# A change to a kernel

A Trainium2 kernel in raw Bass. Each change is traced through the code before it is run; then its result is given, and at the end why.

## The inputs

From the reference program:

~~~python
kernel_name = 'mk_adj_resnorm_d1_adj_r2_a3c173'
_drawn_inputs = setup_inputs
def setup_inputs(seed: int=0):
    np.random.seed(seed)
    _w = jnp.asarray
    def _rec_inputs():
        import jax
        import jax.numpy as jnp
        _gk = jax.random.key(seed)
        x = -0.006082 + 1.001 * jax.random.normal(jax.random.fold_in(_gk, 1), (128, 128, 64), jnp.float32)
        _a = jax.random.bernoulli(jax.random.fold_in(_gk, 2), 0.125, (128, 128, 128))
        _a = jnp.logical_or(_a, jnp.swapaxes(_a, -1, -2))
        _a = jnp.logical_or(_a, jnp.eye(128, dtype=bool))
        _af = _a.astype(jnp.float32)
        _af = _af * jax.random.uniform(jax.random.fold_in(_gk, 3), (128, 128, 128), jnp.float32, 0.05, 4.42607)
        adj = _af
        return (x, adj)
    x, adj = _rec_inputs()
    def _L0_gnn_setup():
        import jax, jax.numpy as jnp
        import numpy as np
        key = jax.random.key(seed)
        ks = jax.random.split(key, 6)
        B, N, F, H, O = (2, 256, 64, 192, 64)
        x = jax.random.normal(ks[0], (B, N, F), dtype=jnp.float32)
        adj = jax.random.normal(ks[1], (B, N, N), dtype=jnp.float32)
        W1 = jax.random.normal(ks[2], (2 * F, H), dtype=jnp.float32) * (1.0 / np.sqrt(2 * F))
        b1 = jax.random.normal(ks[3], (H,), dtype=jnp.float32) * 0.02
        W2 = jax.random.normal(ks[4], (H, O), dtype=jnp.float32) * (1.0 / np.sqrt(H))
        b2 = jax.random.normal(ks[5], (O,), dtype=jnp.float32) * 0.02
        return {'x': x, 'adj': adj, 'W1': W1, 'b1': b1, 'W2': W2, 'b2': b2}
    _L0_gnn_all = _L0_gnn_setup()
    _L0_gnn_in = {k: v for k, v in _L0_gnn_all.items() if k in ('W1', 'b1', 'W2', 'b2')}
    del _L0_gnn_all
    return {'x': x, 'adj': adj, 'L0_gnn_W1': _L0_gnn_in['W1'], 'L0_gnn_b1': _L0_gnn_in['b1'], 'L0_gnn_W2': _L0_gnn_in['W2'], 'L0_gnn_b2': _L0_gnn_in['b2']}
def setup_inputs(seed=0):
    import zlib
    import numpy as np
    out = dict(_drawn_inputs(seed))
    spreads = {}
    factors = {'L0_gnn_b1': 3.864}
    for name, (base, spread) in spreads.items():
        noise = np.random.default_rng([zlib.crc32(name.encode()), seed]).standard_normal(out[name].shape)
        drawn = base * np.exp(spread * noise) if base else spread * noise
        out[name] = jnp.asarray(drawn.astype(out[name].dtype))
    for name, factor in factors.items():
        out[name] = (out[name] * factor).astype(out[name].dtype)
    return out
~~~

## The kernel

This version passes the check below.

~~~python
from contextlib import ExitStack
import concourse.bass as bass
from concourse import mybir
F32 = mybir.dt.float32
F32R = mybir.dt.float32r
BF16 = mybir.dt.bfloat16
I32 = mybir.dt.int32
ALU = mybir.AluOpType
ACT = mybir.ActivationFunctionType
AX = mybir.AxisListType
def wait(engine, semaphore, count):
    if not isinstance(count, int) or count > 0:
        engine.wait_ge(semaphore, count)
def gnn_layer(nc, x, adj, W1, b1, W2, b2, out):
    B, N, F = x.shape
    H = W1.shape[1]
    O = W2.shape[1]
    P = 128
    assert N == P and W1.shape[0] == 2 * F and O == F and B % 2 == 0 and P < H <= P + F
    H2 = H - P
    PER_BANK = 2
    BANKS = 3
    CS = PER_BANK * BANKS
    C = 8
    SLOTS = C * CS
    OC = -(-(N - SLOTS) // CS)
    EPS = 1e-5
    with ExitStack() as ctx:
        def sb(name, shape, dt):
            return ctx.enter_context(nc.sbuf_tensor(name, shape, dt))
        def psum(name, shape, dt):
            return ctx.enter_context(nc.psum_tensor(name, shape, dt))
        def sem(name):
            return ctx.enter_context(nc.semaphore(name))
        ident = sb("ident", [P, P], F32)
        ident_r = sb("ident_r", [P, P], F32R)
        below = sb("below", [P, P], F32)
        below_r = sb("below_r", [P, P], F32R)
        slot_no = sb("slot_no", [P, SLOTS, P], BF16)
        w1a = sb("w1a", [F, H], F32)
        w1b = sb("w1b", [F, H], F32)
        w_uv = sb("w_uv", [F + 1, 2 * H], F32)
        w2_top = sb("w2_top", [P, O], F32)
        w2_low = sb("w2_low", [H2 + 1, O], F32)
        eps = sb("eps", [P, 1], F32)
        adj_in = sb("adj_in", [P, 2, N], F32)
        x_in = sb("x_in", [P, 2, F], F32)
        x_res = sb("x_res", [P, 2, F], F32)
        mask_t = sb("mask_t", [P, N], F32R)
        slot = sb("slot", [P, 2, N], BF16)
        max_deg = sb("max_deg", [1, 2], I32)
        x_t = sb("x_t", [F + 1, N], F32)
        uv = sb("uv", [P, 2 * H], F32)
        uv_r = [sb(f"uv_r{q}", [P, 2, 2 * H + 2], F32R) for q in range(2)]
        relu_u = sb("relu_u", [P, H], F32)
        abs_u = sb("abs_u", [P, 2, H], F32)
        pick_b = sb("pick_b", [P, C, CS * N], BF16)
        pick = [sb(f"pick{q}", [P, C, CS * N], F32R) for q in range(2)]
        part = sb("part", [P, C, H], F32)
        linear0 = sb("linear0", [P, H], F32)
        linear = sb("linear", [P, H], F32)
        acc = [sb(f"acc{q}", [P, H + 1], F32) for q in range(2)]
        over = sb("over", [P, H], F32)
        h_t = sb("h_t", [P, 2 * N], F32)
        z = sb("z", [P, F], F32)
        scrap0 = sb("scrap0", [P, F], F32)
        scrap1 = sb("scrap1", [P, F], F32)
        neg_mean = sb("neg_mean", [P, 1], F32)
        sq_sum = sb("sq_sum", [P, 1], F32)
        std = sb("std", [P, 1], F32)
        rstd = sb("rstd", [P, 1], F32)
        shift = sb("shift", [P, 1], F32)
        y = sb("y", [P, 2, F], F32)
        D = [psum(f"D{i}", [P, BANKS, 512], F32) for i in range(2)]
        pa = psum("pa", [P, 512], F32)
        pv = psum("pv", [P, 512], F32)
        s_w = sem("s_w")
        pool_const = sem("pool_const")
        const = sem("const")
        adj_in_s = [sem("adj_in_s0"), sem("adj_in_s1")]
        x_in_s = [sem("x_in_s0"), sem("x_in_s1")]
        x_res_s = [sem("x_res_s0"), sem("x_res_s1")]
        out_s = [sem("out_s0"), sem("out_s1")]
        adj_t_ready = sem("adj_t_ready")
        x_t_ready = sem("x_t_ready")
        rank_ready = sem("rank_ready")
        uv_ready = sem("uv_ready")
        mv_ready = sem("mv_ready")
        h_t_ready = sem("h_t_ready")
        y_ready = sem("y_ready")
        D_ready = sem("D_ready")
        mask_done = sem("mask_done")
        slot_done = sem("slot_done")
        picked = sem("picked")
        part_done = sem("part_done")
        deg_done = sem("deg_done")
        linear0_done = sem("linear0_done")
        linear_done = sem("linear_done")
        z_done = sem("z_done")
        rstd_done = sem("rstd_done")
        x_t_done = sem("x_t_done")
        uv_done = sem("uv_done")
        high_done = sem("high_done")
        abs_done = sem("abs_done")
        pick_done = sem("pick_done")
        h_t_done = sem("h_t_done")
        mean_done = sem("mean_done")
        sq_done = sem("sq_done")
        std_done = sem("std_done")
        shift_done = sem("shift_done")
        norm_done = sem("norm_done")
        low_done = sem("low_done")
        acc_done = sem("acc_done")
        o_pick = sem("o_pick")
        o_D = sem("o_D")
        o_step = sem("o_step")
        o_acc = sem("o_acc")
        def in_pairs(engine, graph, last=1):
            graph(0, 0)
            graph(1, 1)
            with engine.Fori(1, B // 2 - last) as i:
                graph(2 * i, 0)
                graph(2 * i + 1, 1)
            for b in range(B - 2 * last, B):
                graph(b, b % 2)
        def landed(b, q):
            return 8 * (b - q) + 16
        block = ctx.enter_context(nc.Block())
        @block.sync
        def _(sp):
            sp.dma_start(w1a[:], W1[0:F]).then_inc(s_w, 16)
            sp.dma_start(w1b[:], W1[F:2 * F]).then_inc(s_w, 16)
            sp.dma_start(w_uv[F:F + 1, 0:H], b1.rearrange("(a h) -> a h", a=1)).then_inc(s_w, 16)
            sp.dma_start(w2_top[:], W2[0:P]).then_inc(s_w, 16)
            sp.dma_start(w2_low[0:H2], W2[P:H]).then_inc(s_w, 16)
            sp.dma_start(w2_low[H2:H2 + 1], b2.rearrange("(a o) -> a o", a=1)).then_inc(s_w, 16)
            def load(b, q):
                wait(sp, adj_t_ready, b - 1)
                sp.dma_start(adj_in[:, q], adj[b]).then_inc(adj_in_s[q], 16)
                wait(sp, x_t_ready, b - 1)
                sp.dma_start(x_in[:, q], x[b]).then_inc(x_in_s[q], 16)
            def load_residual(b, q):
                wait(sp, z_done, b - 1)
                sp.dma_start(x_res[:, q], x[b]).then_inc(x_res_s[q], 16)
            def store(b, q):
                sp.wait_ge(norm_done, b + 1)
                sp.dma_start(out[b], y[:, q]).then_inc(out_s[q], 16)
            load(0, 0)
            load(1, 1)
            load_residual(0, 0)
            load(2, 0)
            def graph(b, q):
                if not isinstance(b, int) or b + 3 < B:
                    load(b + 3, 1 - q)
                if not isinstance(b, int) or b + 1 < B:
                    load_residual(b + 1, 1 - q)
                if not isinstance(b, int) or b > 0:
                    store(b - 1, 1 - q)
            in_pairs(sp, graph, last=2)
            store(B - 1, 1)
            for q in range(2):
                sp.wait_ge(out_s[q], 8 * B)
        @block.gpsimd
        def _(pool):
            nc.gpsimd.memset(ident[:], 0.0).then_inc(pool_const, 1)
            nc.gpsimd.memset(below[:], 1.0).then_inc(pool_const, 1)
            nc.gpsimd.memset(eps[:], EPS).then_inc(pool_const, 1)
            for q in range(2):
                nc.gpsimd.memset(uv_r[q][:, :, 2 * H:2 * H + 2].bitcast(F32), 0.0).then_inc(pool_const, 1)
            pool.wait_ge(pool_const, 5)
            for q in range(2):
                nc.gpsimd.memset(uv_r[q][:, 0, 2 * H:2 * H + 1].bitcast(F32), 1.0).then_inc(pool_const, 1)
            nc.gpsimd.affine_select(out=ident[:], in_=ident[:], compare_op=ALU.not_equal, fill=1.0, base=0,
                                    pattern=[[-1, P]], channel_multiplier=1).then_inc(pool_const, 1)
            nc.gpsimd.affine_select(out=below[:], in_=below[:], compare_op=ALU.is_ge, fill=0.0, base=0,
                                    pattern=[[-1, P]], channel_multiplier=1).then_inc(pool_const, 1)
            nc.gpsimd.iota(slot_no[:], [[1, SLOTS], [0, P]], base=1, channel_multiplier=0,
                           allow_small_or_imprecise_dtypes=True).then_inc(pool_const, 1)
            def low(b, q):
                pool.wait_ge(high_done, b + 1)
                nc.gpsimd.tensor_tensor(uv_r[q][:, 1, 0:2 * H], uv[:], uv_r[q][:, 0, 0:2 * H].bitcast(F32),
                                        ALU.subtract).then_inc(low_done, 1)
            def add_part(b, q, c):
                pool.wait_ge(part_done, C * b + c + 1)
                if c == 0:
                    pool.wait_ge(linear_done, b + 1)
                    wait(pool, h_t_ready, b - 1)
                    so_far = linear[:]
                else:
                    pool.wait_ge(acc_done, C * b + c)
                    so_far = acc[q][:, 0:H]
                nc.gpsimd.tensor_tensor(acc[q][:, 0:H], so_far, part[:, c], ALU.add).then_inc(acc_done, 1)
            low(0, 0)
            def graph(b, q):
                add_part(b, q, 0)
                add_part(b, q, 1)
                if not isinstance(b, int) or b + 1 < B:
                    low(b + 1, 1 - q)
                for c in range(2, C):
                    add_part(b, q, c)
            in_pairs(pool, graph)
        @block.scalar
        def _(act):
            def copy_x_t(b):
                act.wait_ge(x_t_ready, b + 1)
                wait(act, uv_ready, b)
                nc.scalar.activation(x_t[0:F, :], pa[0:F, 0:N], ACT.Copy).then_inc(x_t_done, 1)
            def copy_uv(b, q):
                act.wait_ge(uv_ready, b + 1)
                wait(act, low_done, b)
                wait(act, abs_done, b)
                nc.scalar.activation(uv[:], pa[:, 0:2 * H], ACT.Copy).then_inc(uv_done, 1)
                act.wait_ge(uv_done, b + 1)
                wait(act, D_ready, C * (b - 1) + 1)
                nc.scalar.activation(uv_r[q][:, 0, 0:2 * H], uv[:], ACT.Copy).then_inc(high_done, 1)
                wait(act, linear_done, b)
                nc.scalar.activation(relu_u[:], uv[:, 0:H], ACT.Relu)
                wait(act, part_done, C * (b - 1) + 1)
                nc.scalar.activation(abs_u[:, q], uv[:, 0:H], ACT.Abs).then_inc(abs_done, 1)
            def convert(b, q, c):
                act.wait_ge(picked, C * b + c + 1)
                nc.scalar.activation(pick[q][:, c], pick_b[:, c], ACT.Copy).then_inc(pick_done, 1)
            def copy_h_t(b):
                act.wait_ge(h_t_ready, b + 1)
                wait(act, y_ready, b)
                nc.scalar.activation(h_t[:, 0:N], pa[:, 0:N], ACT.Copy)
                nc.scalar.activation(h_t[0:H2 + 1, N:2 * N], pa[0:H2 + 1, N:2 * N], ACT.Copy).then_inc(h_t_done, 1)
            def moments(b):
                act.wait_ge(z_done, b + 1)
                nc.scalar.activation(scrap0[:], z[:], ACT.Copy, scale=-1.0 / F,
                                     accum_out=neg_mean[:]).then_inc(mean_done, 1)
                act.wait_ge(mean_done, b + 1)
                nc.scalar.activation(scrap1[:], z[:], ACT.Square, bias=neg_mean[:],
                                     accum_out=sq_sum[:]).then_inc(sq_done, 1)
                act.wait_ge(sq_done, b + 1)
                nc.scalar.activation(std[:], sq_sum[:], ACT.Sqrt, bias=eps[:], scale=1.0 / F).then_inc(std_done, 1)
            def normalise(b, q):
                act.wait_ge(rstd_done, b + 1)
                nc.scalar.activation(shift[:], neg_mean[:], ACT.Copy, scale=rstd[:]).then_inc(shift_done, 1)
                act.wait_ge(shift_done, b + 1)
                wait(act, out_s[q], landed(b, q) - 16)
                nc.scalar.activation(y[:, q], z[:], ACT.Identity, bias=shift[:],
                                     scale=rstd[:]).then_inc(norm_done, 1)
            act.wait_ge(pool_const, 10)
            copy_x_t(0)
            copy_uv(0, 0)
            for c in range(C):
                convert(0, 0, c)
            def graph(b, q):
                more = not isinstance(b, int) or b + 1 < B
                before = not isinstance(b, int) or b > 0
                if more:
                    copy_x_t(b + 1)
                    copy_uv(b + 1, 1 - q)
                if before:
                    copy_h_t(b - 1)
                if more:
                    for c in range(4):
                        convert(b + 1, 1 - q, c)
                if before:
                    moments(b - 1)
                if more:
                    for c in range(4, 6):
                        convert(b + 1, 1 - q, c)
                if before:
                    normalise(b - 1, 1 - q)
                if more:
                    for c in range(6, C):
                        convert(b + 1, 1 - q, c)
            in_pairs(act, graph)
            copy_h_t(B - 1)
            moments(B - 1)
            normalise(B - 1, 1)
        @block.vector
        def _(dve):
            dve.wait_ge(pool_const, 10)
            nc.vector.tensor_copy(ident_r[:], ident[:])
            nc.vector.tensor_copy(below_r[:], below[:])
            nc.vector.memset(x_t[F:F + 1, :], 1.0)
            nc.vector.memset(w_uv[F:F + 1, H:2 * H], 0.0)
            dve.wait_ge(s_w, 96)
            nc.vector.tensor_tensor(w_uv[0:F, 0:H], w1a[:], w1b[:], ALU.add)
            nc.vector.tensor_scalar(w_uv[0:F, H:2 * H], w1b[:], -1.0, None, ALU.mult)
            nc.vector.tensor_scalar(w2_top[:], w2_top[:], 0.5, None, ALU.mult)
            nc.vector.tensor_scalar(w2_low[:], w2_low[:], 0.5, None, ALU.mult).then_inc(const, 1)
            def make_mask(b):
                dve.wait_ge(adj_t_ready, b + 1)
                wait(dve, mv_ready, b)
                nc.vector.tensor_scalar(mask_t[:], pv[:, 0:N], 0.0, None, ALU.is_gt).then_inc(mask_done, 1)
            def number_slots(b, q):
                dve.wait_ge(rank_ready, b + 1)
                dve.wait_ge(mask_done, b + 1)
                nc.vector.tensor_tensor(slot[:, q], pv[:, 0:N], mask_t[:].bitcast(F32), ALU.mult)
                nc.vector.tensor_reduce(max_deg[0:1, q:q + 1], pv[0:1, 0:N], AX.X, ALU.max).then_inc(slot_done, 1)
            def pick_slots(b, q, c):
                dve.wait_ge(slot_done, b + 1)
                wait(dve, pick_done, C * (b - 1) + c + 1)
                nc.vector.tensor_tensor(pick_b[:, c].rearrange("p (s j) -> p s j", s=CS),
                                        slot[:, q].unsqueeze(1).to_broadcast([P, CS, N]),
                                        slot_no[:, CS * c:CS * c + CS], ALU.is_equal).then_inc(picked, 1)
            def linear_part(b, q):
                dve.wait_ge(mv_ready, b + 1)
                wait(dve, h_t_ready, b - 1)
                nc.vector.tensor_scalar(acc[q][:, H:H + 1], pv[:, H:H + 1], 2.0, None, ALU.mult).then_inc(deg_done, 1)
                dve.wait_ge(abs_done, b + 1)
                nc.vector.scalar_tensor_tensor(out=linear0[:], in0=abs_u[:, q], scalar=-float(SLOTS),
                                               in1=pv[:, 0:H], op0=ALU.mult, op1=ALU.add).then_inc(linear0_done, 1)
                dve.wait_ge(deg_done, b + 1)
                dve.wait_ge(linear0_done, b + 1)
                wait(dve, acc_done, C * (b - 1) + 1)
                nc.vector.scalar_tensor_tensor(out=linear[:], in0=relu_u[:], scalar=acc[q][:, H:H + 1],
                                               in1=linear0[:], op0=ALU.mult, op1=ALU.add).then_inc(linear_done, 1)
            def sum_abs(c, to):
                d = D[c % 2][:, :, 0:PER_BANK * H].rearrange("p b (s h) -> p h b s", s=PER_BANK)
                return nc.vector.tensor_reduce(to, d, AX.XY, ALU.add, apply_absolute_value=True)
            def sum_chunk(b, c):
                dve.wait_ge(D_ready, C * b + c + 1)
                wait(dve, acc_done, C * (b - 1) + c + 1)
                sum_abs(c, part[:, c]).then_inc(part_done, 1)
            def residual(b, q):
                dve.wait_ge(y_ready, b + 1)
                dve.wait_ge(x_res_s[q], landed(b, q))
                wait(dve, norm_done, b)
                nc.vector.tensor_tensor(z[:], pv[:, 0:F], x_res[:, q], ALU.add).then_inc(z_done, 1)
            def invert(b):
                dve.wait_ge(std_done, b + 1)
                nc.vector.reciprocal(rstd[:], std[:]).then_inc(rstd_done, 1)
            def overflow(b, q):
                most = nc.vector.value_load(max_deg[0:1, q:q + 1], min_val=0, max_val=N)
                with nc.vector.If(most > SLOTS):
                    dve.wait_ge(acc_done, C * (b + 1))
                    nc.vector.tensor_scalar(slot[:, q], slot[:, q], -float(SLOTS), None, ALU.add).then_inc(o_step, 1)
                    nc.vector.scalar_tensor_tensor(out=acc[q][:, 0:H], in0=abs_u[:, q], scalar=-float(OC * CS),
                                                   in1=acc[q][:, 0:H], op0=ALU.mult, op1=ALU.add).then_inc(o_acc, 1)
                    with dve.Fori(0, OC) as o:
                        dve.wait_ge(o_step, (OC + 1) * b + o + 1)
                        nc.vector.tensor_tensor(pick[q][:, 0].rearrange("p (s j) -> p s j", s=CS),
                                                slot[:, q].unsqueeze(1).to_broadcast([P, CS, N]),
                                                slot_no[:, 0:CS], ALU.is_equal).then_inc(o_pick, 1)
                        dve.wait_ge(o_D, OC * b + o + 1)
                        nc.vector.tensor_scalar(slot[:, q], slot[:, q], -float(CS), None, ALU.add).then_inc(o_step, 1)
                        sum_abs(0, over[:]).then_inc(o_acc, 1)
                        dve.wait_ge(o_acc, (2 * OC + 1) * b + 2 * o + 2)
                        nc.vector.tensor_tensor(acc[q][:, 0:H], acc[q][:, 0:H], over[:], ALU.add).then_inc(o_acc, 1)
                with nc.vector.Else():
                    nc.vector.sem_inc(o_step, OC + 1)
                    nc.vector.sem_inc(o_pick, OC)
                    nc.vector.sem_inc(o_acc, 2 * OC + 1)
            make_mask(0)
            number_slots(0, 0)
            for c in range(C):
                pick_slots(0, 0, c)
            linear_part(0, 0)
            def graph(b, q):
                more = not isinstance(b, int) or b + 1 < B
                before = not isinstance(b, int) or b > 0
                sum_chunk(b, 0)
                if more:
                    make_mask(b + 1)
                sum_chunk(b, 1)
                if more:
                    number_slots(b + 1, 1 - q)
                sum_chunk(b, 2)
                if more:
                    pick_slots(b + 1, 1 - q, 0)
                sum_chunk(b, 3)
                if more:
                    pick_slots(b + 1, 1 - q, 1)
                    pick_slots(b + 1, 1 - q, 2)
                sum_chunk(b, 4)
                if more:
                    linear_part(b + 1, 1 - q)
                    pick_slots(b + 1, 1 - q, 3)
                sum_chunk(b, 5)
                if before:
                    residual(b - 1, 1 - q)
                if more:
                    pick_slots(b + 1, 1 - q, 4)
                sum_chunk(b, 6)
                if more:
                    pick_slots(b + 1, 1 - q, 5)
                    pick_slots(b + 1, 1 - q, 6)
                if before:
                    invert(b - 1)
                sum_chunk(b, 7)
                if more:
                    pick_slots(b + 1, 1 - q, 7)
                overflow(b, q)
            in_pairs(dve, graph)
            residual(B - 1, 1)
            invert(B - 1)
        @block.tensor
        def _(pe):
            def transposes(b, q):
                if isinstance(b, int) and b < 3:
                    wait(pe, linear_done, b)
                    wait(pe, uv_done, b)
                wait(pe, z_done, b - 2)
                wait(pe, h_t_done, b - 2)
                pe.wait_ge(adj_in_s[q], landed(b, q))
                pe.wait_ge(x_in_s[q], landed(b, q))
                pe.transpose(pv[:, 0:N], adj_in[:, q], ident[:]).then_inc(adj_t_ready, 1)
                pe.transpose(pa[0:F, 0:N], x_in[:, q], ident[:]).then_inc(x_t_ready, 1)
            def count_neighbours(b):
                pe.wait_ge(mask_done, b + 1)
                pe.matmul(pv[:, 0:N], below_r[:], mask_t[:], start=True, stop=True).then_inc(rank_ready, 1)
            def project(b):
                pe.wait_ge(x_t_done, b + 1)
                pe.matmul(pa[:, 0:2 * H], x_t[:], w_uv[:], start=True, stop=True).then_inc(uv_ready, 1)
            def mask_times_v(b, q):
                pe.wait_ge(slot_done, b + 1)
                pe.wait_ge(high_done, b + 1)
                pe.wait_ge(low_done, b + 1)
                pe.matmul(pv[:, 0:H + 2], mask_t[:], uv_r[q][:, 0, H:2 * H + 2], start=True, stop=False)
                pe.matmul(pv[:, 0:H + 2], mask_t[:], uv_r[q][:, 1, H:2 * H + 2], start=False,
                          stop=True).then_inc(mv_ready, 1)
            def transpose_sum(b, q):
                pe.wait_ge(acc_done, C * (b + 1))
                wait(pe, uv_done, min(b + 3, B) if isinstance(b, int) else b + 3)
                pe.transpose(pa[:, 0:N], acc[q][:, 0:P], ident[:])
                pe.transpose(pa[0:H2 + 1, N:2 * N], acc[q][:, P:H + 1], ident[:]).then_inc(h_t_ready, 1)
            def project_back(b):
                pe.wait_ge(h_t_done, b + 1)
                wait(pe, linear_done, min(b + 3, B) if isinstance(b, int) else b + 3)
                pe.matmul(pv[:, 0:O], h_t[:, 0:N], w2_top[:], start=True, stop=False)
                pe.matmul(pv[:, 0:O], h_t[0:H2 + 1, N:2 * N], w2_low[:], start=False,
                          stop=True).then_inc(y_ready, 1)
            def differences(q, c, chunk):
                d = D[c % 2]
                for k in range(BANKS):
                    for part_no in range(2):
                        u = uv_r[q][:, part_no, 0:H].unsqueeze(1).to_broadcast([P, PER_BANK, H])
                        pe.matmul(d[:, k, 0:PER_BANK * H].rearrange("p (s h) -> p s h", s=PER_BANK),
                                  ident_r[:], u, start=part_no == 0, stop=False)
                for k in range(BANKS):
                    for s in range(PER_BANK):
                        one_hot = chunk[:, (PER_BANK * k + s) * N:(PER_BANK * k + s + 1) * N]
                        for part_no in range(2):
                            last = pe.matmul(d[:, k, s * H:s * H + H], one_hot, uv_r[q][:, part_no, H:2 * H],
                                             start=False, stop=s == PER_BANK - 1 and part_no == 1)
                return last
            def chunk(b, q, c):
                wait(pe, part_done, C * b + c - 1)
                pe.wait_ge(pick_done, C * b + c + 1)
                differences(q, c, pick[q][:, c]).then_inc(D_ready, 1)
            def overflow(b, q):
                most = nc.tensor.value_load(max_deg[0:1, q:q + 1], min_val=0, max_val=N)
                with nc.tensor.If(most > SLOTS):
                    with pe.Fori(0, OC) as o:
                        pe.wait_ge(o_pick, OC * b + o + 1)
                        differences(q, 0, pick[q][:, 0]).then_inc(o_D, 1)
                    pe.wait_ge(o_acc, (2 * OC + 1) * (b + 1))
                with nc.tensor.Else():
                    nc.tensor.sem_inc(o_D, OC)
            pe.wait_ge(const, 1)
            transposes(0, 0)
            count_neighbours(0)
            project(0)
            mask_times_v(0, 0)
            def graph(b, q):
                more = not isinstance(b, int) or b + 1 < B
                before = not isinstance(b, int) or b > 0
                chunk(b, q, 0)
                if more:
                    transposes(b + 1, 1 - q)
                chunk(b, q, 1)
                if more:
                    count_neighbours(b + 1)
                    project(b + 1)
                chunk(b, q, 2)
                if before:
                    transpose_sum(b - 1, 1 - q)
                chunk(b, q, 3)
                if more:
                    mask_times_v(b + 1, 1 - q)
                chunk(b, q, 4)
                if before:
                    project_back(b - 1)
                for c in range(5, C):
                    chunk(b, q, c)
                overflow(b, q)
            in_pairs(pe, graph)
            transpose_sum(B - 1, 1)
            project_back(B - 1)
_INS = ['x', 'adj', 'L0_gnn_W1', 'L0_gnn_b1', 'L0_gnn_W2', 'L0_gnn_b2']
_OUTS = [((128, 128, 64), 'float32')]
def kernel(**inputs):
    import numpy as _np
    import concourse.bacc as _bacc
    from concourse import mybir as _mybir
    from concourse.bass_utils import run_bass_kernel_spmd as _run
    nc = _bacc.Bacc("TRN2", target_bir_lowering=False, num_devices=1)
    arrays, args = {}, []
    for name in _INS:
        a = _np.ascontiguousarray(inputs[name])
        arrays[f"in_{name}_dram"] = a
        args.append(nc.dram_tensor(f"in_{name}_dram", a.shape, _mybir.dt.from_np(a.dtype), kind="ExternalInput").ap())
    for i, (shape, dtype) in enumerate(_OUTS):
        dt = _mybir.dt.from_np(_np.dtype(dtype))
        args.append(nc.dram_tensor(f"out_{i}_dram", shape, dt, kind="ExternalOutput").ap())
    gnn_layer(nc, *args)
    r = _run(nc, [arrays], core_ids=[0])
    got = tuple(r.results[0][f"out_{i}_dram"] for i in range(len(_OUTS)))
    return got[0]
~~~

## The check

Each version is built for the chip and then run in the instruction-level simulator with its race detector on. The run must end, and the outputs must be finite and agree with the reference within bounds. A version can fail by a data race, a semaphore race, a deadlock, NaN or inf, wrong values, a read of memory that it has not written, or a refusal by the build. The simulator fills memory that was never written with NaN and refuses most reads of bytes that still belong to an earlier tile.

## Change 1, to the kernel above

~~~diff
--- before.py
+++ after.py
@@ -21,9 +21,9 @@
     PER_BANK = 2
     BANKS = 3
     CS = PER_BANK * BANKS
-    C = 8
+    C = 7
     SLOTS = C * CS
-    OC = -(-(N - SLOTS) // CS)
+    OC = -(-(N - SLOTS - CS) // CS)
     EPS = 1e-5
     with ExitStack() as ctx:
         def sb(name, shape, dt):
@@ -36,7 +36,7 @@
         ident_r = sb("ident_r", [P, P], F32R)
         below = sb("below", [P, P], F32)
         below_r = sb("below_r", [P, P], F32R)
-        slot_no = sb("slot_no", [P, SLOTS, P], BF16)
+        slot_no = sb("slot_no", [P, SLOTS + CS, P], BF16)
         w1a = sb("w1a", [F, H], F32)
         w1b = sb("w1b", [F, H], F32)
         w_uv = sb("w_uv", [F + 1, 2 * H], F32)
@@ -54,9 +54,10 @@
         uv_r = [sb(f"uv_r{q}", [P, 2, 2 * H + 2], F32R) for q in range(2)]
         relu_u = sb("relu_u", [P, H], F32)
         abs_u = sb("abs_u", [P, 2, H], F32)
-        pick_b = sb("pick_b", [P, C, CS * N], BF16)
-        pick = [sb(f"pick{q}", [P, C, CS * N], F32R) for q in range(2)]
+        pick_b = sb("pick_b", [P, C + 1, CS * N], BF16)
+        pick = [sb(f"pick{q}", [P, C + 1, CS * N], F32R) for q in range(2)]
         part = sb("part", [P, C, H], F32)
+        part_x = sb("part_x", [P, H], F32)
         linear0 = sb("linear0", [P, H], F32)
         linear = sb("linear", [P, H], F32)
         acc = [sb(f"acc{q}", [P, H + 1], F32) for q in range(2)]
@@ -111,6 +112,10 @@
         norm_done = sem("norm_done")
         low_done = sem("low_done")
         acc_done = sem("acc_done")
+        x_D_ready = sem("x_D_ready")
+        x_part_done = sem("x_part_done")
+        x_less = sem("x_less")
+        x_acc_done = sem("x_acc_done")
         o_pick = sem("o_pick")
         o_D = sem("o_D")
         o_step = sem("o_step")
@@ -152,11 +157,12 @@
             def graph(b, q):
                 if not isinstance(b, int) or b + 3 < B:
                     load(b + 3, 1 - q)
+                if not isinstance(b, int) or b > 1:
+                    store(b - 2, q)
                 if not isinstance(b, int) or b + 1 < B:
                     load_residual(b + 1, 1 - q)
-                if not isinstance(b, int) or b > 0:
-                    store(b - 1, 1 - q)
             in_pairs(sp, graph, last=2)
+            store(B - 2, 0)
             store(B - 1, 1)
             for q in range(2):
                 sp.wait_ge(out_s[q], 8 * B)
@@ -174,7 +180,7 @@
                                     pattern=[[-1, P]], channel_multiplier=1).then_inc(pool_const, 1)
             nc.gpsimd.affine_select(out=below[:], in_=below[:], compare_op=ALU.is_ge, fill=0.0, base=0,
                                     pattern=[[-1, P]], channel_multiplier=1).then_inc(pool_const, 1)
-            nc.gpsimd.iota(slot_no[:], [[1, SLOTS], [0, P]], base=1, channel_multiplier=0,
+            nc.gpsimd.iota(slot_no[:], [[1, SLOTS + CS], [0, P]], base=1, channel_multiplier=0,
                            allow_small_or_imprecise_dtypes=True).then_inc(pool_const, 1)
             def low(b, q):
                 pool.wait_ge(high_done, b + 1)
@@ -190,6 +196,18 @@
                     pool.wait_ge(acc_done, C * b + c)
                     so_far = acc[q][:, 0:H]
                 nc.gpsimd.tensor_tensor(acc[q][:, 0:H], so_far, part[:, c], ALU.add).then_inc(acc_done, 1)
+            def add_extra(b, q):
+                most = nc.gpsimd.value_load(max_deg[0:1, q:q + 1], min_val=0, max_val=N)
+                with nc.gpsimd.If(most > SLOTS):
+                    pool.wait_ge(acc_done, C * (b + 1))
+                    nc.gpsimd.tensor_tensor(acc[q][:, 0:H], acc[q][:, 0:H], abs_u[:, q],
+                                            ALU.subtract).then_inc(x_less, 1)
+                    pool.wait_ge(x_less, b + 1)
+                    pool.wait_ge(x_part_done, b + 1)
+                    nc.gpsimd.tensor_tensor(acc[q][:, 0:H], acc[q][:, 0:H], part_x[:], ALU.add).then_inc(x_acc_done, 1)
+                with nc.gpsimd.Else():
+                    nc.gpsimd.sem_inc(x_less, 1)
+                    nc.gpsimd.sem_inc(x_acc_done, 1)
             low(0, 0)
             def graph(b, q):
                 add_part(b, q, 0)
@@ -198,6 +216,7 @@
                     low(b + 1, 1 - q)
                 for c in range(2, C):
                     add_part(b, q, c)
+                add_extra(b, q)
             in_pairs(pool, graph)
         @block.scalar
         def _(act):
@@ -216,9 +235,10 @@
                 wait(act, linear_done, b)
                 nc.scalar.activation(relu_u[:], uv[:, 0:H], ACT.Relu)
                 wait(act, part_done, C * (b - 1) + 1)
-                nc.scalar.activation(abs_u[:, q], uv[:, 0:H], ACT.Abs).then_inc(abs_done, 1)
+                wait(act, x_acc_done, b - 1)
+                nc.scalar.activation(abs_u[:, q], uv[:, 0:H], ACT.Abs, scale=float(CS)).then_inc(abs_done, 1)
             def convert(b, q, c):
-                act.wait_ge(picked, C * b + c + 1)
+                act.wait_ge(picked, (C + 1) * b + c + 1)
                 nc.scalar.activation(pick[q][:, c], pick_b[:, c], ACT.Copy).then_inc(pick_done, 1)
             def copy_h_t(b):
                 act.wait_ge(h_t_ready, b + 1)
@@ -244,30 +264,31 @@
             act.wait_ge(pool_const, 10)
             copy_x_t(0)
             copy_uv(0, 0)
-            for c in range(C):
+            for c in range(C + 1):
                 convert(0, 0, c)
             def graph(b, q):
                 more = not isinstance(b, int) or b + 1 < B
-                before = not isinstance(b, int) or b > 0
                 if more:
                     copy_x_t(b + 1)
                     copy_uv(b + 1, 1 - q)
-                if before:
+                if not isinstance(b, int) or b > 0:
                     copy_h_t(b - 1)
                 if more:
-                    for c in range(4):
+                    for c in range(3):
                         convert(b + 1, 1 - q, c)
-                if before:
-                    moments(b - 1)
-                if more:
-                    for c in range(4, 6):
+                if not isinstance(b, int) or b > 1:
+                    moments(b - 2)
+                if more:
+                    for c in range(3, 6):
                         convert(b + 1, 1 - q, c)
-                if before:
-                    normalise(b - 1, 1 - q)
-                if more:
-                    for c in range(6, C):
+                if not isinstance(b, int) or b > 1:
+                    normalise(b - 2, q)
+                if more:
+                    for c in range(6, C + 1):
                         convert(b + 1, 1 - q, c)
             in_pairs(act, graph)
+            moments(B - 2)
+            normalise(B - 2, 0)
             copy_h_t(B - 1)
             moments(B - 1)
             normalise(B - 1, 1)
@@ -291,10 +312,11 @@
                 dve.wait_ge(rank_ready, b + 1)
                 dve.wait_ge(mask_done, b + 1)
                 nc.vector.tensor_tensor(slot[:, q], pv[:, 0:N], mask_t[:].bitcast(F32), ALU.mult)
+                wait(dve, x_acc_done, b - 1)
                 nc.vector.tensor_reduce(max_deg[0:1, q:q + 1], pv[0:1, 0:N], AX.X, ALU.max).then_inc(slot_done, 1)
             def pick_slots(b, q, c):
                 dve.wait_ge(slot_done, b + 1)
-                wait(dve, pick_done, C * (b - 1) + c + 1)
+                wait(dve, pick_done, (C + 1) * (b - 1) + c + 1)
                 nc.vector.tensor_tensor(pick_b[:, c].rearrange("p (s j) -> p s j", s=CS),
                                         slot[:, q].unsqueeze(1).to_broadcast([P, CS, N]),
                                         slot_no[:, CS * c:CS * c + CS], ALU.is_equal).then_inc(picked, 1)
@@ -303,7 +325,7 @@
                 wait(dve, h_t_ready, b - 1)
                 nc.vector.tensor_scalar(acc[q][:, H:H + 1], pv[:, H:H + 1], 2.0, None, ALU.mult).then_inc(deg_done, 1)
                 dve.wait_ge(abs_done, b + 1)
-                nc.vector.scalar_tensor_tensor(out=linear0[:], in0=abs_u[:, q], scalar=-float(SLOTS),
+                nc.vector.scalar_tensor_tensor(out=linear0[:], in0=abs_u[:, q], scalar=-float(C),
                                                in1=pv[:, 0:H], op0=ALU.mult, op1=ALU.add).then_inc(linear0_done, 1)
                 dve.wait_ge(deg_done, b + 1)
                 dve.wait_ge(linear0_done, b + 1)
@@ -325,68 +347,85 @@
             def invert(b):
                 dve.wait_ge(std_done, b + 1)
                 nc.vector.reciprocal(rstd[:], std[:]).then_inc(rstd_done, 1)
-            def overflow(b, q):
+            def spill(b, q, o):
+                dve.wait_ge(o_step, (OC + 1) * b + o + 1)
+                nc.vector.tensor_tensor(pick[q][:, 0].rearrange("p (s j) -> p s j", s=CS),
+                                        slot[:, q].unsqueeze(1).to_broadcast([P, CS, N]),
+                                        slot_no[:, 0:CS], ALU.is_equal).then_inc(o_pick, 1)
+                wait(dve, o_acc, 3 * (OC * b + o))
+                nc.vector.tensor_tensor(acc[q][:, 0:H], acc[q][:, 0:H], abs_u[:, q], ALU.subtract).then_inc(o_acc, 1)
+                dve.wait_ge(o_D, OC * b + o + 1)
+                nc.vector.tensor_scalar(slot[:, q], slot[:, q], -float(CS), None, ALU.add).then_inc(o_step, 1)
+                sum_abs(0, over[:]).then_inc(o_acc, 1)
+                dve.wait_ge(o_acc, 3 * (OC * b + o) + 2)
+                nc.vector.tensor_tensor(acc[q][:, 0:H], acc[q][:, 0:H], over[:], ALU.add).then_inc(o_acc, 1)
+            def beyond(b, q):
                 most = nc.vector.value_load(max_deg[0:1, q:q + 1], min_val=0, max_val=N)
                 with nc.vector.If(most > SLOTS):
-                    dve.wait_ge(acc_done, C * (b + 1))
-                    nc.vector.tensor_scalar(slot[:, q], slot[:, q], -float(SLOTS), None, ALU.add).then_inc(o_step, 1)
-                    nc.vector.scalar_tensor_tensor(out=acc[q][:, 0:H], in0=abs_u[:, q], scalar=-float(OC * CS),
-                                                   in1=acc[q][:, 0:H], op0=ALU.mult, op1=ALU.add).then_inc(o_acc, 1)
-                    with dve.Fori(0, OC) as o:
-                        dve.wait_ge(o_step, (OC + 1) * b + o + 1)
-                        nc.vector.tensor_tensor(pick[q][:, 0].rearrange("p (s j) -> p s j", s=CS),
-                                                slot[:, q].unsqueeze(1).to_broadcast([P, CS, N]),
-                                                slot_no[:, 0:CS], ALU.is_equal).then_inc(o_pick, 1)
-                        dve.wait_ge(o_D, OC * b + o + 1)
-                        nc.vector.tensor_scalar(slot[:, q], slot[:, q], -float(CS), None, ALU.add).then_inc(o_step, 1)
-                        sum_abs(0, over[:]).then_inc(o_acc, 1)
-                        dve.wait_ge(o_acc, (2 * OC + 1) * b + 2 * o + 2)
-                        nc.vector.tensor_tensor(acc[q][:, 0:H], acc[q][:, 0:H], over[:], ALU.add).then_inc(o_acc, 1)
+                    dve.wait_ge(x_D_ready, b + 1)
+                    wait(dve, x_acc_done, b)
+                    sum_abs(1, part_x[:]).then_inc(x_part_done, 1)
+                    with nc.vector.If(most > SLOTS + CS):
+                        dve.wait_ge(x_acc_done, b + 1)
+                        nc.vector.tensor_scalar(slot[:, q], slot[:, q], -float(SLOTS + CS), None,
+                                                ALU.add).then_inc(o_step, 1)
+                        spill(b, q, 0)
+                        with nc.vector.If(most > SLOTS + 2 * CS):
+                            with dve.Fori(1, OC) as o:
+                                spill(b, q, o)
+                        with nc.vector.Else():
+                            dve.wait_ge(o_acc, 3 * (OC * b + 1))
+                            nc.vector.sem_inc(o_step, OC - 1)
+                            nc.vector.sem_inc(o_pick, OC - 1)
+                            nc.vector.sem_inc(o_acc, 3 * (OC - 1))
+                    with nc.vector.Else():
+                        nc.vector.sem_inc(o_step, OC + 1)
+                        nc.vector.sem_inc(o_pick, OC)
+                        nc.vector.sem_inc(o_acc, 3 * OC)
                 with nc.vector.Else():
+                    nc.vector.sem_inc(x_part_done, 1)
                     nc.vector.sem_inc(o_step, OC + 1)
                     nc.vector.sem_inc(o_pick, OC)
-                    nc.vector.sem_inc(o_acc, 2 * OC + 1)
+                    nc.vector.sem_inc(o_acc, 3 * OC)
             make_mask(0)
             number_slots(0, 0)
-            for c in range(C):
+            for c in range(C + 1):
                 pick_slots(0, 0, c)
             linear_part(0, 0)
             def graph(b, q):
                 more = not isinstance(b, int) or b + 1 < B
-                before = not isinstance(b, int) or b > 0
                 sum_chunk(b, 0)
                 if more:
                     make_mask(b + 1)
                 sum_chunk(b, 1)
                 if more:
                     number_slots(b + 1, 1 - q)
+                    pick_slots(b + 1, 1 - q, 0)
                 sum_chunk(b, 2)
                 if more:
-                    pick_slots(b + 1, 1 - q, 0)
+                    pick_slots(b + 1, 1 - q, 1)
                 sum_chunk(b, 3)
                 if more:
-                    pick_slots(b + 1, 1 - q, 1)
+                    linear_part(b + 1, 1 - q)
                     pick_slots(b + 1, 1 - q, 2)
                 sum_chunk(b, 4)
                 if more:
-                    linear_part(b + 1, 1 - q)
                     pick_slots(b + 1, 1 - q, 3)
+                    pick_slots(b + 1, 1 - q, 4)
                 sum_chunk(b, 5)
-                if before:
-                    residual(b - 1, 1 - q)
-                if more:
-                    pick_slots(b + 1, 1 - q, 4)
-                sum_chunk(b, 6)
                 if more:
                     pick_slots(b + 1, 1 - q, 5)
                     pick_slots(b + 1, 1 - q, 6)
-                if before:
-                    invert(b - 1)
-                sum_chunk(b, 7)
+                if not isinstance(b, int) or b > 1:
+                    invert(b - 2)
+                sum_chunk(b, 6)
                 if more:
                     pick_slots(b + 1, 1 - q, 7)
-                overflow(b, q)
+                beyond(b, q)
+                if not isinstance(b, int) or b > 0:
+                    residual(b - 1, 1 - q)
             in_pairs(dve, graph)
+            invert(B - 2)
             residual(B - 1, 1)
             invert(B - 1)
         @block.tensor
@@ -416,6 +455,7 @@
                           stop=True).then_inc(mv_ready, 1)
             def transpose_sum(b, q):
                 pe.wait_ge(acc_done, C * (b + 1))
+                pe.wait_ge(x_acc_done, b + 1)
                 wait(pe, uv_done, min(b + 3, B) if isinstance(b, int) else b + 3)
                 pe.transpose(pa[:, 0:N], acc[q][:, 0:P], ident[:])
                 pe.transpose(pa[0:H2 + 1, N:2 * N], acc[q][:, P:H + 1], ident[:]).then_inc(h_t_ready, 1)
@@ -440,17 +480,36 @@
                                              start=False, stop=s == PER_BANK - 1 and part_no == 1)
                 return last
             def chunk(b, q, c):
-                wait(pe, part_done, C * b + c - 1)
-                pe.wait_ge(pick_done, C * b + c + 1)
+                if c == 0:
+                    wait(pe, part_done, C * b)
+                elif c == 1:
+                    wait(pe, x_part_done, b)
+                else:
+                    pe.wait_ge(part_done, C * b + c - 1)
+                pe.wait_ge(pick_done, (C + 1) * b + c + 1)
                 differences(q, c, pick[q][:, c]).then_inc(D_ready, 1)
-            def overflow(b, q):
+            def spill(b, q, o):
+                pe.wait_ge(o_pick, OC * b + o + 1)
+                differences(q, 0, pick[q][:, 0]).then_inc(o_D, 1)
+            def beyond(b, q):
                 most = nc.tensor.value_load(max_deg[0:1, q:q + 1], min_val=0, max_val=N)
                 with nc.tensor.If(most > SLOTS):
-                    with pe.Fori(0, OC) as o:
-                        pe.wait_ge(o_pick, OC * b + o + 1)
-                        differences(q, 0, pick[q][:, 0]).then_inc(o_D, 1)
-                    pe.wait_ge(o_acc, (2 * OC + 1) * (b + 1))
+                    pe.wait_ge(part_done, C * b + C - 1)
+                    pe.wait_ge(pick_done, (C + 1) * b + C + 1)
+                    differences(q, 1, pick[q][:, C]).then_inc(x_D_ready, 1)
+                    with nc.tensor.If(most > SLOTS + CS):
+                        spill(b, q, 0)
+                        with nc.tensor.If(most > SLOTS + 2 * CS):
+                            with pe.Fori(1, OC) as o:
+                                spill(b, q, o)
+                        with nc.tensor.Else():
+                            pe.wait_ge(o_acc, 3 * (OC * b + 1))
+                            nc.tensor.sem_inc(o_D, OC - 1)
+                        pe.wait_ge(o_acc, 3 * OC * (b + 1))
+                    with nc.tensor.Else():
+                        nc.tensor.sem_inc(o_D, OC)
                 with nc.tensor.Else():
+                    nc.tensor.sem_inc(x_D_ready, 1)
                     nc.tensor.sem_inc(o_D, OC)
             pe.wait_ge(const, 1)
             transposes(0, 0)
@@ -473,12 +532,11 @@
                 chunk(b, q, 3)
                 if more:
                     mask_times_v(b + 1, 1 - q)
-                chunk(b, q, 4)
+                for c in range(4, C):
+                    chunk(b, q, c)
+                beyond(b, q)
                 if before:
                     project_back(b - 1)
-                for c in range(5, C):
-                    chunk(b, q, c)
-                overflow(b, q)
             in_pairs(pe, graph)
             transpose_sum(B - 1, 1)
             project_back(B - 1)
~~~

### Trace

1. Hunks in order.
- `C` 8→7, so `SLOTS`=42; `OC`=ceil((128-42-6)/6)=14, as before.
- `slot_no`, `pick_b` and `pick` gain one chunk beyond `C`; `part` shrinks; `part_x` is new.
- New semaphores `x_D_ready`, `x_part_done`, `x_less`, `x_acc_done`.
- SP stores graph b-2 instead of b-1, before `load_residual`.
- GpSimd gains `add_extra`.
- ScalarE: `abs_u` is scaled by 6 and waits on `x_acc_done`; picked counts use C+1; moments and normalise lag two graphs.
- VectorE: `max_deg` waits on `x_acc_done`; `linear0` scale is -7; nested `beyond` and `spill`; residual moves to the graph's end, invert lags two.
- TensorE: `transpose_sum` waits on `x_acc_done`; new chunk waits; `beyond`; `project_back` goes last.

2. Space and shapes. `slot_no` has 42+6=48 rows, as before. `pick_b` and `pick` have 8 chunks, as before. `part` loses H columns and `part_x` adds H, so the total is unchanged. Index `pick[q][:, C]` is 7, inside 8. `slot_no[:, 42:48]` is written by the longer iota, which `pool_const` 10 covers.

3. Arithmetic. `abs_u` = 6|u|. `linear0` takes -7·6|u| = -42|u|, matching 42 slots. With a taken extra chunk the sum has 6|u| too much, and `add_extra` subtracts `abs_u` once. Each `spill` subtracts it once per chunk of six. Slots are lowered by 48 before spill, then by 6 per trip: 48+84=132 covers 128. The integers down to -132 are exact in BF16. If `most` ≤ 54, one spill suffices, since 49..54 are compared as 1..6. Values agree.

4. Is D reused too early? With C=7, chunks 0,2,4,6 use D[0] and 1,3,5 use D[1]. Chunk 0 of graph b waits for `part_done` 7b, so chunk 6 of b-1 has been read. Chunk 1 waits for `x_part_done` b, the extra's read of D[1]; without an extra, chunk 5's read is covered by chunk 0's 7b. Chunk 2 waits for 7b+1. The extra waits `C * b + C - 1`=7b+6, which is chunk 5's read. Spill 0 writes D[0] after `o_pick`, which VectorE issues after `x_acc_done` b+1, and that needs `acc_done` 7(b+1), hence all parts. No bank collision.

5. Pick buffers. `pick_done` counts eight per graph: chunk c waits 8b+c+1, the extra 8b+8, and `pick_slots` 8(b-1)+c+1. At b=1, c=7 that is 8, the first graph's last conversion. Could the conversion for b+1 overwrite `pick[1-q][:,7]` while the extra of b-1 reads it? It needs `picked` 8(b+1)+8, issued after `sum_chunk(b,6)`, whose matmuls follow that extra on TensorE in order. Spill's overwrite of `pick[q][:,0]` follows `D_ready` of chunk 0, and the conversion for b+2 follows `rank_ready` b+3, behind TensorE's `beyond(b)`. Closed.

6. acc, `abs_u`, `part_x`. GpSimd waits `acc_done` 7(b+1), subtracts, waits `x_less` b+1 and `x_part_done` b+1, then adds. The Trainium skill, in its GPSIMD reference, warns that consecutive Pool instructions are no barrier between the cores; here every dependent pair has a wait. `part_x` is rewritten after `wait(dve, x_acc_done, b)`. VectorE touches acc after `x_acc_done` b+1. `copy_uv(b)` rewrites `abs_u[q]` after `x_acc_done` b-1 (the GpSimd read in b-2) and `part_done` 7(b-1)+1, issued after VectorE's spill of b-2. `uv_r[q]` is rewritten after `D_ready` 7(b-1)+1, past every matmul of b-2.

7. `max_deg` has a third reader. `number_slots(b+1)` waits `x_acc_done` b, set by GpSimd after its load for b-1. TensorE's load for b-1 precedes the matmul behind `rank_ready` b+2. The GpSimd load for b itself follows `part_done`, which descends from `slot_done` through `picked`. Ordered.

8. Spill counters. `o_acc` before trip o is 3(14b+o); subtract gives +1, `sum_abs` +2, the add waits +2 and gives +3. The next trip waits for that before touching acc, and `over` is rewritten only after. `o_step` is 15 per graph: 1 plus 14, or 1+1+13 on the short path, or 15 skipped. `o_pick` and `o_D` are 14 on each path. Before the short path's `sem_inc`, both engines wait `3 * (OC * b + 1)`, so sequencer increments cannot overtake engine ones. After a full loop, TensorE waits 42(b+1) before later work, and VectorE cannot reach the next `beyond` without later `D_ready`. For `x_acc_done`, the next graph's `acc_done` chain drains the earlier add before a `sem_inc`. `x_part_done` is similarly waited by chunk 1. No semaphore race.

9. The pv bank, with residual and `project_back` late. In graph b: `mask_times_v(b+1)`, `linear_part(b+1)`, then `project_back(b-1)` waits `linear_done` b+2, exactly that part. `transposes(b+2)` in the next graph waits `z_done` b, so `residual(b-1)` has read pv. `transposes(2)` has its explicit `linear_done` 2; `transposes(3)` follows `project_back(0)`'s wait for 3.
At the tail no transpose separates `residual(B-2)` from `project_back(B-1)`. Is its pv read unordered now that it follows the last chunk? `project_back(B-1)` waits `h_t_done` B; ScalarE issues `copy_h_t(B-1)` only after `moments(B-2)`, which waits `z_done` B-1=127. That closes it. `project_back(B-2)` follows chunk 2's `part_done`, issued behind `residual(B-3)`.

10. The pa bank. `transpose_sum(b-1)` waits `uv_done` b+2. Before it, `transposes(b+1)` waited `h_t_done` b-1. At the end, `project_back(B-2)` waited `h_t_done` B-1 before `transpose_sum(B-1)`. The h_t overwrite waits `y_ready`. Sound.

11. Deadlock, middle graph b. ScalarE: `copy_uv(b+1)` needs `x_acc_done` b (previous graph); conversions 0..2; moments(b-2) needs `z_done` b-1, at the end of VectorE graph b-1; conversions 3..5; normalise needs `invert(b-2)`, after picks 5 and 6, which wait only for `slot_done`, already met at pick 0, and for the previous graph's conversions. `residual(b-1)` needs `norm_done` b-1 and `y_ready` b; `project_back` needs `h_t_done` b, given early. TensorE `beyond` does not need residual. `add_extra` needs `x_part_done`, given before VectorE waits on `x_acc_done` b+1. No cycle.
Tail: `invert(B-2)`, normalise, then `copy_h_t(B-1)`, `project_back(B-1)`, `residual(B-1)` proceed in turn.

12. SP. Graph b: load b+3, store b-2 (`norm_done` b-1), residual b+1 (`z_done` b). The residual b+1 is needed at the end of graph b+1's successor. Load b+3 is needed in graph b+2. Normalise(b-2) waits for store b-4, issued earlier. Graphs 0,1, then 2..123, then 124..127, plus stores 126 and 127 make 64 stores per q, 1024 = 8B.

13. Statistics. `neg_mean`, `rstd` and z are reused only after `norm_done`; `invert(b-2)` follows `std_done`, which follows normalise(b-3). Nothing is overwritten early.

14. Operands: GpSimd works on SBUF only; Abs takes an immediate scale; nested If and Fori use forms already present. GpSimd's `value_load` is the one new use by that engine, and the Trainium skill does not say more of it. The riskiest access is the final pv write, closed by `moments(B-2)` before `copy_h_t(B-1)`. The forecast is a pass.

Verdict before the run: it passes the check (chance of passing: 87 in 100).

### Result

The version passed the check.

## Why change 1 passed

A near version failed with a data race:

~~~text
RaceCondition: Single-core race (core 0)
WRITE(max_deg) without proper synchronization with prior op READ(max_deg) which is Pool_sequencer instruction #62, but this WRITE is only synchronized with Pool_sequencer instructions through #51.
Prior Instruction I-255 :  PL TensorLoad out=[R[Pool_tmp_load_max_deg_254]] in=[dt.int32@max_deg_set+1:[[2, 1], [1, 1]]] 
Current Instruction I-1169 : DVE TensorReduce out=[dt.int32@max_deg_set+1:[[2, 1], [1, 1]]] in=[dt.float32@pv_set:[[512, 1], [1, 128]]] op=AluOpType.max axis=AxisListType.X  update:S[slot_done]++1
~~~

From that version to this one:

~~~diff
--- before.py
+++ after.py
@@ -279,7 +279,11 @@
                 if not isinstance(b, int) or b > 1:
                     moments(b - 2)
+                if more:
+                    for c in range(3, 6):
+                        convert(b + 1, 1 - q, c)
+                if not isinstance(b, int) or b > 1:
                     normalise(b - 2, q)
                 if more:
-                    for c in range(3, C + 1):
+                    for c in range(6, C + 1):
                         convert(b + 1, 1 - q, c)
             in_pairs(act, graph)
@@ -309,4 +313,5 @@
                 dve.wait_ge(mask_done, b + 1)
                 nc.vector.tensor_tensor(slot[:, q], pv[:, 0:N], mask_t[:].bitcast(F32), ALU.mult)
+                wait(dve, x_acc_done, b - 1)
                 nc.vector.tensor_reduce(max_deg[0:1, q:q + 1], pv[0:1, 0:N], AX.X, ALU.max).then_inc(slot_done, 1)
             def pick_slots(b, q, c):
@@ -397,6 +402,4 @@
                     number_slots(b + 1, 1 - q)
                     pick_slots(b + 1, 1 - q, 0)
-                if not isinstance(b, int) or b > 1:
-                    invert(b - 2)
                 sum_chunk(b, 2)
                 if more:
@@ -414,4 +417,6 @@
                     pick_slots(b + 1, 1 - q, 5)
                     pick_slots(b + 1, 1 - q, 6)
+                if not isinstance(b, int) or b > 1:
+                    invert(b - 2)
                 sum_chunk(b, 6)
                 if more:
~~~

The easiest place to break is `max_deg`. `add_extra` gives it a new GpSimd reader, while `number_slots(b, q)` rewrites the same column two graphs later. Without a new wait, the nearest links from VectorE to GpSimd are `sum_chunk`'s wait on `acc_done` and `linear_part`'s wait on `mv_ready`, which TensorE raises after its wait on `low_done`. For `number_slots(b+1)`, after `sum_chunk(b, 1)`, these reach 7(b-1)+2, the second `add_part` of graph b-1, and `low(b)`, which GpSimd issues right after it. The `value_load` in `add_extra(b-1)` comes after all seven, so it stays uncovered, unless graph b-1 has more than `SLOTS + CS` slots, where `beyond(b-1)` waits for `x_acc_done` b.

This version has `wait(dve, x_acc_done, b - 1)` directly before the reduce. Both arms of `add_extra` raise `x_acc_done` after the load, so for graph b the count b-1 covers the load of b-2.

The near version lacks that line. Its message names exactly this pair: the GpSimd `TensorLoad` of `max_deg_set+1` (I-255) and the VectorE `TensorReduce` into it (I-1169), synchronized only through #51 while the read is #62. The other differing lines move conversions and `invert`, and touch no `max_deg` access. The rule, from the message, is that an overwrite must be ordered after another engine's sequencer read.

On a chip. No chip run of this version is shown, and a pass in the simulator leaves that open.

The trace in hindsight. The forecast was right. Step 7 decided it: "`number_slots(b+1)` waits `x_acc_done` b, set by GpSimd after its load for b-1" recounts correctly.

Step 6 is false in "VectorE touches acc after `x_acc_done` b+1": `linear_part(b, q)` writes `acc[q][:, H:H + 1]` earlier. That column is guarded by `h_t_ready` b-1, and GpSimd uses only `0:H`, so the outcome stands.

Step 14 called the last pv write riskiest; its closing chain, `z_done` 127 before `copy_h_t(B-1)`, holds. Step 14 is also false in two places. An `If` nested in an `If` was not a form already present, and `value_load` is not GpSimd's one new use, since its `If`, `Else` and `sem_inc` are new too. The pass settles in the simulator that the build takes these forms and that they run.

To carry over. When a change makes another engine load a flag such as `max_deg` into a register, check that the next overwrite of that flag waits on an increment the new reader issues after its load, on both arms of the branch. A wait on that engine's earlier work does not cover the load.
